# A change to a kernel

A Trainium2 kernel in raw Bass. Each change is traced through the code before it is run; then its result is given, and at the end why.

## The inputs

The reference program's inputs, by name, type and shape:

~~~text
L0_attn_x: float32 [2, 1024, 128]
L0_attn_norm_w: float32 [128]
L0_attn_Wq: float32 [128, 128]
L0_attn_Wk: float32 [128, 128]
L0_attn_Wv: float32 [128, 128]
L0_attn_Wqf: float32 [8, 16]
L0_attn_Wkf: float32 [8, 16]
L0_attn_Wout: float32 [256, 128]
L0_ffn_Wgate: float32 [128, 8]
L0_ffn_bgate: float32 [8]
L0_ffn_W1: float32 [8, 128, 256]
L0_ffn_b1: float32 [8, 256]
L0_ffn_W2: float32 [8, 128, 256]
L0_ffn_b2: float32 [8, 256]
L0_ffn_Wg: float32 [8, 256, 256]
L0_ffn_bg: float32 [8, 256]
L0_ffn_Wl: float32 [8, 256, 256]
L0_ffn_bl: float32 [8, 256]
L0_ffn_W3: float32 [8, 256, 128]
L0_ffn_b3: float32 [8, 128]
~~~

## The kernel

This version passes the check below. Parts that the changes do not touch are left out, as marked.

~~~python
from contextlib import ExitStack
import numpy as np
import concourse.bass as bass
from concourse import mybir
ALU = mybir.AluOpType
ACT = mybir.ActivationFunctionType
AX = mybir.AxisListType
F32 = mybir.dt.float32
BF16 = mybir.dt.bfloat16
B, T, D = 2, 1024, 128
H, HD = 16, 8
WINDOW = 64
CH = 128
NC = B * T // CH
GC = 4
NG = NC // GC
GT = GC * CH
UNITS = 4
UD = HD + 1
NF = UD * (UD + 1) // 2
FS = 48
SLOTW = 288
PR = 2 * FS
# ... lines 24 to 28 left out
KR = KP + WINDOW + 2
BIG = -1.0e30
E, F = 8, 256
# ... lines 32 to 34 left out
ROW = D + 2 * E
# ... lines 36 to 39 left out
def constants():
# ... lines 41 to 70 left out
    vals = np.zeros((CH, NC, 2, 2), np.float32)
# ... lines 72 to 85 left out
def build(nc, ins, con, out):
    with ExitStack() as ctx:
        sb = lambda n, s, d=F32: ctx.enter_context(nc.sbuf_tensor(n, s, d))
        sem = lambda n: ctx.enter_context(nc.semaphore(n))
# ... lines 90 to 94 left out
        ident = sb("ident", [128, 128])
# ... lines 96 to 98 left out
        state_t = sb("state_t", [128, 2 * PR])
# ... lines 100 to 119 left out
        kv_tok = sb("kv_tok", [CH, NC, 3, D])
        rest = sb("rest", [D, 3, GT])
        w12_ = sb("w12", [D, E * 2 * F])
        wgl_ = sb("wgl", [128, E * 2 * 2 * F])
# ... lines 124 to 126 left out
        ks_ = sb("ks", [128, 2, 2, H, CH], BF16)
        qas, qs, as_, ks = qas_[0:KR], qas_[0:KR, :, 0], qas_[0:KR, :, 1], ks_[0:KR]
# ... lines 129 to 133 left out
        state = sb("state", [PR, 2, 2, CH])
# ... lines 135 to 154 left out
        vals = sb("vals", [CH, NC, 2, 2])
        before = sb("before", [128, 128], BF16)
        ones = sb("ones", [128, 128], BF16)
        count = sb("count", [128, E])
# ... lines 159 to 163 left out
        onehot = sb("onehot", [CH, 2, E])
        member = sb("member", [CH, E], BF16)
        egap = sb("egap", [CH, 1])
        wsum = sb("wsum", [CH, 1])
        parts2 = sb("parts2", [CH, 2, 2, E])
        place = sb("place", [CH, E])
        placed = sb("placed", [CH, 2, E])
        slotf = sb("slotf", [CH, 2])
        slot = sb("slot", [CH, 2, 2], mybir.dt.uint32)
        routed_row = sb("routed_row", [CH, 2, ROW])
# ... lines 174 to 183 left out
        w12 = w12_[:].rearrange("p (e f) -> p e f", e=E)
        wgl = wgl_[:].rearrange("p (e k f) -> p e k f", e=E, k=2)
        b3 = sb("b3", [128, E, D])
        w3 = sb("w3", [128, E, 2, D])
        biasT = sb("biasT", [128, E, 8])
        bcol = sb("bcol", [128, 4, 8])
        late0 = kv_tok[:].rearrange("p c w d -> p (c w d)")
        wb12 = late0[:, 0:8 * F].rearrange("p (a f) -> p a f", a=4)
        wbgl = late0[:, 8 * F:16 * F].rearrange("p (a k f) -> p a k f", a=2, k=2)
# ... lines 193 to 197 left out
        xin = sb("xin", [CH, 4, ROW])
        mweight = sb("mweight", [CH, 4])
        mrowid = sb("mrowid", [CH, 4], mybir.dt.uint32)
        res = [ks_[:].rearrange("p a w h t -> p (a w h t)").bitcast(F32)[:, 2048 * k:2048 * (k + 1)].rearrange("p (c d) -> p c d", c=NC) for k in range(2)]
# ... lines 202 to 207 stand in the diff
        still_ready = sem("still_ready")
        wstep, wstep_c = sem("wstep"), sem("wstep_c")
        mv_ready, ve_ready, pow_ready, rb_ready, h_ready = (sem(n) for n in ("mv_ready", "ve_ready", "pow_ready", "rb_ready", "h_ready"))
        hps_ready, hT_ready = sem("hps_ready"), sem("hT_ready")
        proj_ready, part0, rest1, part1, part2 = (sem(n) for n in ("proj_ready", "part0", "rest1", "part1", "part2"))
        kv_proj, kv_even, kv_odd = sem("kv_proj"), sem("kv_even"), sem("kv_odd")
        parts_out = [sem(f"parts_out{g}") for g in range(NG)]
# ... lines 215 to 218 left out
        us, ut_done, v1_ready, phik_ready, cross_ready, kv_ready, state_t_ready, state_turned, state_done, state_zeroed = (sem(n) for n in ("us", "ut_done", "v1_ready", "phik_ready", "cross_ready", "kv_ready", "state_t_ready", "state_turned", "state_done", "state_zeroed"))
        st_ready, exp_done, out_ready, evac_done = sem("st_ready"), sem("exp_done"), sem("out_ready"), sem("evac_done")
        t_out, t_cat, cat_copied, wout_ready = (sem(n) for n in ("t_out", "t_cat", "cat_copied", "wout_ready"))
        den_ready, rec_ready, att_ready = (sem(n) for n in ("den_ready", "rec_ready", "att_ready"))
        xaffine, xh_ready, x1_ready, st2_done, mv2_ready, ve2_ready, rstd2_ready, h2_ready = (
            sem(n) for n in ("xaffine", "xh_ready", "x1_ready", "st2_done", "mv2_ready", "ve2_ready", "rstd2_ready", "h2_ready"))
# ... lines 225 to 228 left out
        (r_logit, r_top, r_idx, r_idxf, r_oh, r_member, r_egap, r_ws, r_w, r_w2, r_tmp, r_row, r_place, r_placed, r_slotf, r_slot,
         r_count, pos_ready, staged, scattered) = tuple(sem(n) for n in (
             "r_logit", "r_top", "r_idx", "r_idxf", "r_oh", "r_member", "r_egap", "r_ws", "r_w", "r_w2", "r_tmp", "r_row", "r_place",
             "r_placed", "r_slotf", "r_slot", "r_count", "pos_ready", "staged")) + ([sem("scattered0"), sem("scattered1")],)
        tab, tail_ready, table_ready, padded, first_padded = sem("tab"), sem("tail_ready"), sem("table_ready"), sem("padded"), sem("first_padded")
        e_in = sem("e_in")
# ... lines 235 to 239 left out
        res_in = [sem(f"res_in{g}") for g in range(NG)]
        res_sum, out_sum = sem("res_sum"), sem("out_sum")
        BETWEEN = (((12, 128), (12, 128), (6, 512), (7, 512)), ((0, 0), (6, 128), (6, 512), (0, 0)))
        TX, X2, X1, G, L, Y = SQ, ST, A, (OUT0, OUT1), (KV, TR), PHI
        def slot32(tile, h):
            lo = 128 * (h // 4 % 2) + 32 * (h % 4)
            return tile[:, h // 8, lo:lo + 32]
        def values16(tile, lo, hi):
            return tile.rearrange("p a (r x) -> p a r x", r=2)[:, :, :, 0:128].rearrange("p a r (g f) -> p a r g f", f=32)[:, :, :, :, lo:hi]
        def folded(c):
            return c % (T // CH) != T // CH - 1, c - c // (T // CH)
        def run_steps(engine, step, places=()):
# ... lines 252 to 260 left out
            for j in range(-2, NT + 1):
                for d in places:
                    if 0 <= j + d < NT:
                        expert_of(j + d)
# ... lines 265 to 271 stand in the diff
        def part_of(g, t, part):
            if t == 1:
                return kp[:, part, bass.ds(g * GT + WINDOW, GT)]
# ... lines 275 to 280 stand in the diff
                row = engine.value_load(tail_i[0:1, e:e + 1], min_val=0, max_val=E * REGION - CH)
                engine.dma_start(routed[bass.ds(row, CH), :], padrows[:]).then_inc(padded, 16)
        block = ctx.enter_context(nc.Block())
        @block.sync
        def _(sp):
            for g in range(NG):
                sp.dma_start(x_all[:, g * GC:(g + 1) * GC], x_dram[:, g * GC:(g + 1) * GC]).then_inc(x_in[g], 16)
            for dst, src in ((wfeat[:, 0, :], ins["WqfT"]), (wfeat[:, 1, :], ins["WkfT"]), (blockdiag[:], con["blockdiag"]), (wqT[:], ins["WqT"])):
                sp.dma_start(dst, src).then_inc(f_in, 16)
            for p in range(2):
                sp.dma_start(qs[KP:KR, p], con["qrows"]).then_inc(s_in, 16)
                sp.dma_start(as_[KP:KR, p], con["arows"]).then_inc(s_in, 16)
                for w in range(2):
                    sp.dma_start(ks[KP:KR, p, w], con["krows"]).then_inc(s_in, 16)
            for dst, name in ((minus_ident, "minus_ident"), (sums, "sums"), (epslin, "epslin")):
                sp.dma_start(dst[:].rearrange("r a f -> r (a f)") if name == "sums" else dst[:], con[name]).then_inc(c_in, 16)
            def router_in():
                for dst, name in ((iota8, "iota8"), (region0, "region0"), (vals[:].rearrange("p c k w -> p (c k w)"), "vals"), (before, "before"), (ones, "ones"),
                                  (padrows, "padrows"), (tiles, "tiles"), (count, "region0")):
                    sp.dma_start(dst[:], con[name]).then_inc(r_in, 16)
                sp.dma_start(wout[:, 0, :], ins["Wout"][0:D, :]).then_inc(r_in, 16)
                sp.dma_start(wout[:, 1, :], ins["Wout"][D:2 * D, :]).then_inc(r_in, 16)
                sp.dma_start(wgate[:], ins["Wgate"]).then_inc(r_in, 16)
                sp.dma_start(bgate[:], ins["bgate"].rearrange("(a e) -> a e", a=1).to_broadcast([128, E])).then_inc(r_in, 16)
            def write_parts(g):
                sp.wait_ge(part2, 3 * (g + 1))
                for p in range(3):
                    sp.dma_start(qa_parts[p, :, :, :, g * GT:(g + 1) * GT].rearrange("d a h t -> h d a t"),
                                 qa[:, :, p, g * GT:(g + 1) * GT]).then_inc(parts_out[g], 16)
                    lo = WINDOW + g * GT if g else 0
                    sp.dma_start(k_parts[2 - p, :, :, lo:WINDOW + (g + 1) * GT].rearrange("d h t -> h d t"),
                                 kp[:, p, lo:WINDOW + (g + 1) * GT]).then_inc(parts_out[g], 16)
# ... lines 313 to 316 left out
            def load_keys(c, p, w, landed):
                for s, qp, kpp, n in RUNS:
                    lo = c * CH + w * WINDOW
                    sp.dma_start(ks[HD * s:HD * (s + n), p, w],
                                 k_parts[kpp:kpp + n, :, :, lo:lo + CH].rearrange("s d h t -> (s d) h t")).then_inc(landed, 16)
            def load_stack(c):
# ... lines 323 to 326 left out
                if p == 0:
                    sp.dma_start(ks[ROW_VALID:ROW_VALID + 1, p, 0], con["valid"][c:c + 1]).then_inc(keys0_in[p], 16)
# ... lines 329 to 335 left out
            router_in()
            write_parts(0)
            sp.wait_ge(parts_out[0], 16 * WRITES)
            sp.wait_ge(s_in, 16 * 8)
# ... lines 340 to 361 stand in the diff
            def load_tile(j, k):
                if j >= 4:
                    sp.wait_ge(tx_ready, j - 3)
                    sp.wait_ge(meta_copied, j - 3)
# ... lines 366 to 370 left out
                if j >= E:
# ... lines 372 to 374 left out
                    sp.dma_start(wb12[:, k, :], w12[:, bass.ds(e, 1), :].rearrange("p a f -> p (a f)")).then_inc(wb12_in[k], 16)
            for j in range(4):
                load_tile(j, j)
            sp.wait_ge(e_in, 16 * N_E)
# ... lines 379 to 388 left out
            for g in range(NG):
                sp.dma_start(res[0][:, g * GC:(g + 1) * GC], half_of_results(0)[:, g * GC:(g + 1) * GC]).then_inc(res_in[g], 16)
            for g in range(NG):
                sp.wait_ge(out_sum, g + 1)
                sp.dma_start(out.rearrange("b (c p) d -> p (b c) d", p=CH)[:, g * GC:(g + 1) * GC], x_all[:, g * GC:(g + 1) * GC]).then_inc(done, 16)
            sp.wait_ge(done, 16 * NG)
        @block.tensor
        def _(pe):
            mm = nc.tensor.matmul
            def keep_running(times, cols):
                for _ in range(times):
                    mm(ps[:, PHI, 0:cols], still[:, 0:128], still[:, 0:cols], start=True, stop=True)
            def weights_folded():
                pe.wait_ge(f_in, 16 * N_F)
                mm(ps[:, KV, 0:D], wfeat[:, 0, :], wfeat[:, 1, :], start=True, stop=True).then_inc(wstep, 1)
                pe.wait_ge(wstep_c, 1)
                mm(ps[:, PHI, 0:D], wqT[:], mblk[:], start=True, stop=True).then_inc(wstep, 1)
            def transposes(g):
                pe.wait_ge(h_ready, g + 1)
                if not isinstance(g, int) or g:
                    pe.wait_ge(hT_ready, g)
                for cc in range(GC):
                    t = nc.tensor.transpose(ps[:, TR, cc * CH:(cc + 1) * CH], h_tok[:, cc, :], ident[:])
                t.then_inc(hps_ready, 1)
            def group(g, last):
                pe.wait_ge(hT_ready, g + 1)
                if not g:
                    pe.wait_ge(w_in, 16 * N_W)
                for t, w in enumerate((wq[:], wkv[:, 0, :], wa[:])):
                    if not isinstance(g, int) or g:
                        pe.wait_ge(rest1, 3 * (g - 1) + t + 1)
                    if not g and t == 2:
                        weights_folded()
                        pe.wait_ge(wstep_c, 2)
                    mm(ps[:, SQ + t, :], w, hT[:, bass.ds(g * GT + WINDOW, GT)], start=True, stop=True).then_inc(proj_ready, 1)
# ... lines 424 to 432 stand in the diff
                       start=True, stop=True).then_inc(kv_proj, 1)
            pe.wait_ge(still_ready, 1)
            keep_running(18, 512)
# ... lines 436 to 438 left out
            for g in range(NG):
                group(g, g == NG - 1)
            pe.wait_ge(kv_even, NC // 2)
            pe.wait_ge(kv_odd, NC // 2)
            pe.wait_ge(rest1, 3 * NG)
# ... lines 444 to 459 stand in the diff
                        pe.wait_ge(r_logit, c - 2)
                    for k in range(2):
                        nc.tensor.transpose(ps[:, TR, k * CH:(k + 1) * CH], linT[:, 1 - p, k, :], ident[:])
                    for k in range(2):
                        t = nc.tensor.transpose(ps[:, TR, (2 + k) * CH:(3 + k) * CH], winT[:, 1 - p, k, :], ident[:])
                    t.then_inc(t_out, 1)
                if u == 1 and (has[1] or has[2]):
                    if has[1]:
                        pe.wait_ge(att_ready, c)
# ... lines 469 to 475 stand in the diff
                        for k in range(2):
                            t = nc.tensor.transpose(ps[:, TR, k * CH:(k + 1) * CH], att[:, k * H:(k + 1) * H].rearrange("p h d -> p (h d)"), ident[:])
                    if has[2]:
                        pe.wait_ge(h2_ready, c - 1)
                        t = nc.tensor.transpose(ps[:, TR, 2 * CH:3 * CH], h2[:, p, :], ident[:])
# ... lines 481 to 487 stand in the diff
                        t = mm(ps[:, TR, 384:384 + D], catT[:, 1, :], wout[:, 1, :], start=False, stop=True)
                    if has[2]:
# ... lines 490 to 497 stand in the diff
                    pe.wait_ge(keys0_in[p], (QUARTER + 16 * (1 - p)) * (i + 1))
                    pe.wait_ge(win_in[p], QUARTER * (i + 1))
                if not isinstance(n, int) or n:
                    pe.wait_ge(max_done, n)
# ... lines 502 to 511 stand in the diff
                    pe.wait_ge(lin_in[p], QUARTER * (n // (2 * UNITS) + 1))
                    pe.wait_ge(keys1_in[p], QUARTER * (n // (2 * UNITS) + 1))
                if not isinstance(n, int) or n:
                    pe.wait_ge(square_done, n)
                for g in range(4):
                    t = mm(ps[:, A, g * CH:(g + 1) * CH], ks[:, p, 1, 4 * u + g, :], as_[:, p, 4 * u + g, :], start=True, stop=True)
                t.then_inc(a_ready, 1)
                if u % 2 == 0:
                    if n:
                        pe.wait_ge(phisq_done, n // 2)
                    for r in range(2):
                        t = mm(ps[0:PR, PHI, :], sums[:, r, :], as_[:, p, 4 * (u + r):4 * (u + r) + 4, :], start=r == 0, stop=r == 1)
                    t.then_inc(phi_ready, 1)
            def chunk(c, p, i):
                later, kf = folded(c)
                for u in range(UNITS):
# ... lines 528 to 530 left out
                        window_scores(n + 1, u + 1, p, i)
                    elif c < NC - 1:
                        window_scores(n + 1, 0, 1 - p, i + p)
                    if c and u:
# ... lines 535 to 546 stand in the diff
                        pe.wait_ge(exp_done, n)
                    for hh in range(8):
                        h = 8 * hf + hh
                        mm(ps[:, ST, hh * WINDOW:(hh + 1) * WINDOW], ks[:, p, j, h, :], qs[:, p, h, j * WINDOW:(j + 1) * WINDOW],
                           start=(hh == 0), stop=False, skip_group_check=True)
                    for hh in range(8):
                        t = mm(ps[:, ST, hh * WINDOW:(hh + 1) * WINDOW],
                               (modd if hh % 2 else mhigh)[:, u % 2, hh // 2:hh // 2 + 1].to_broadcast([128, 128]), minus_ident[:],
# ... lines 555 to 562 left out
                    bank = OUT0 + pair % 2
                    if u % 2 == 0:
# ... lines 565 to 567 left out
                        if c % (T // CH):
                            pe.wait_ge(state_done, folded(c - 1)[1] + 1)
                        elif c:
                            pe.wait_ge(state_zeroed, 1)
                        for g in range(4):
                            t = mm(ps[32 * g:32 * g + 32, bank, 0:CH], state[:, c % 2, j, 32 * g:32 * g + 32], phiq[:, pair % 2, g, :],
# ... lines 574 to 592 left out
                    for hh in range(8):
                        g, r = hh % 4, hh // 4
                        at = CH + hf * WINDOW
# ... lines 596 to 606 left out
            pe.wait_ge(x1_ready, NC)
            pe.wait_ge(r_count, NC)
            keep_running(30, 512)
            pe.wait_ge(e_in, 16 * N_E)
            def flat(ap):
                return ap.rearrange("p a f -> p (a f)")
            def step(j, k, turn, expert):
# ... lines 614 to 639 left out
                if on(2):
# ... lines 641 to 643 left out
                    nc.tensor.transpose(ps[:, TX, 0:CH], xin[:, (k + 2) % 4, 0:D], ident[:]).then_inc(tx_ready, 1)
                if on(0):
# ... lines 646 to 658 left out
                    for h in range(2):
                        for r in range(2):
                            t = mm(ps[:, L[h], 0:CH], w[:, r, F + h * 128:F + (h + 1) * 128], z[:, q, r, :],
# ... lines 662 to 665 left out
        def _(act):
            a_ = nc.scalar.activation
            act.dma_start(ident[:], con["ident"]).then_inc(i_in, 16)
            act.dma_start(norm_w[:], ins["norm_w"].rearrange("(d a) -> d a", a=1)).then_inc(n_in, 16)
            for dst, src in ((wq[:], ins["Wq"]), (wkv[:, 0, :], ins["Wk"]), (wkv[:, 1, :], ins["Wv"])):
                act.dma_start(dst, src).then_inc(w_in, 16)
            act.wait_ge(n_in, 16)
            def normed(g):
                act.wait_ge(hps_ready, g + 1)
                a_(hT[:, bass.ds(g * GT + WINDOW, GT)], ps[:, TR, :], ACT.Copy, scale=norm_w[:, 0:1]).then_inc(hT_ready, 1)
            def group(g, last):
                for t in range(3):
                    if not g and t == 2:
                        act.wait_ge(wstep, 2)
                        nc.scalar.mul(wa[:], ps[:, PHI, 0:D], 0.5).then_inc(wstep_c, 1)
                    act.wait_ge(proj_ready, 3 * g + t + 1)
                    a_(part_of(g, t, 0), ps[:, SQ + t, :], ACT.Copy, scale=float(HD) ** -0.5 if t == 0 else 1.0).then_inc(part0, 1)
                for t in range(3):
                    act.wait_ge(rest1, 3 * g + t + 1)
                    nc.scalar.copy(part_of(g, t, 1), rest[:, t, :]).then_inc(part1, 1)
                if not last:
# ... lines 687 to 693 stand in the diff
            def gap_exp(r):
                act.wait_ge(r_top, r + 1)
                a_(egap[:], top[:, 0:1], ACT.Exp, scale=-1.0, bias=top[:, 1:2]).then_inc(r_egap, 1)
            def post(c, u):
# ... lines 698 to 700 left out
                if u == 0 and has[1]:
                    if c > 1:
                        act.wait_ge(x1_ready, c - 1)
                    a_(xh[:], x_all[:, c - 1, :], ACT.Identity, scale=xscale[:, c - 1:c], bias=xbias[:, c - 1:c]).then_inc(xh_ready, 1)
                if u == 1 and (has[1] or has[2]):
                    lo, hi = (0 if has[1] else 2), (3 if has[2] else 2)
                    act.wait_ge(t_cat, c)
                    nc.scalar.copy(catT[:, lo:hi].rearrange("p k t -> p (k t)"), ps[:, TR, lo * CH:hi * CH]).then_inc(cat_copied, 1)
                if u == 3 and has[2] and c >= NC:
                    gap_exp(c - 2)
            def squares(n, u):
                act.wait_ge(a_ready, n + 1)
                if not isinstance(n, int) or n > 1:
                    act.wait_ge(out_ready, n - 1)
                a_(amat[:, u % 2].rearrange("p g t -> p (g t)"), ps[:, A, :], ACT.Square).then_inc(square_done, 1)
                if u % 2 == 0:
                    act.wait_ge(phi_ready, n // 2 + 1)
                    a_(phiq[:, n // 2 % 2].rearrange("p g t -> p (g t)"), ps[0:PR, PHI, :], ACT.Square).then_inc(phisq_done, 1)
            def chunk(c, p):
                later, kf = folded(c)
                for u in range(UNITS):
# ... lines 722 to 726 left out
                    a_(pmat[:, u % 2].rearrange("p g t -> p (g t)"), ps[:, ST, :], ACT.Exp).then_inc(exp_done, 1)
                    if later and u == 2:
                        act.wait_ge(kv_ready, 2 * kf + 2)
                        if kf:
                            act.wait_ge(state_turned, kf)
                        nc.scalar.copy(state_t[:], ps[:, KV, 0:2 * PR]).then_inc(state_t_ready, 1)
                    if later and u == 3:
# ... lines 734 to 740 stand in the diff
                        bank, a = OUT0 + pair % 2, u // 2
                        act.wait_ge(out_ready, n + 1)
                        if c > 1:
                            act.wait_ge(t_out, c - 1)
                        nc.scalar.copy(linT[:, p, a, :], ps[:, bank, 0:CH])
                        nc.scalar.copy(winT[:, p, :, a * WINDOW:(a + 1) * WINDOW],
                                       ps[:, bank, CH:2 * CH].rearrange("p (k t) -> p k t", k=2)).then_inc(evac_done, 1)
# ... lines 748 to 754 left out
            act.wait_ge(e_in, 16 * N_E)
            def step(j, k, turn, expert):
                on = lambda d: 0 <= j + d < NT
                half = lambda h: slice(h * 128, (h + 1) * 128)
# ... lines 759 to 764 left out
                if on(2):
# ... lines 766 to 768 left out
                    nc.scalar.copy(xT[:, k % 2, :], ps[:, TX, 0:CH]).then_inc(xT_copied, 1)
# ... lines 770 to 783 left out
            for g in range(NG):
                act.dma_start(res[1][:, g * GC:(g + 1) * GC], half_of_results(1)[:, g * GC:(g + 1) * GC]).then_inc(res_in[g], 16)
        @block.vector
        def _(dve):
            v = nc.vector
            v.memset(still[:], 0.0).then_inc(still_ready, 1)
            v.memset(hT[:, 0:WINDOW], 0.0).then_inc(settled, 1)
            var = mv[:, :, 1]
            def statistics(g):
                at = slice(g * GC, (g + 1) * GC)
# ... lines 794 to 802 left out
                v.tensor_scalar(vareps[:, 1, at], var[:, at], 1.0 + EPS_RMS, EPS_RMS * EPS_LN, ALU.mult, ALU.add).then_inc(ve_ready, 1)
            def residual_affine():
                dve.wait_ge(pow_ready, NG + 1)
                v.scalar_tensor_tensor(out=xbias[:], in0=mv[:, :, 0], scalar=-1.0, in1=rstd[:], op0=ALU.mult, op1=ALU.mult)
                v.tensor_scalar(xscale[:], rstd[:], 1.0, None, ALU.add).then_inc(xaffine, 1)
            def weights_masked():
                dve.wait_ge(f_in, 16 * N_F)
                dve.wait_ge(wstep, 1)
                v.tensor_tensor(mblk[:], ps[:, KV, 0:D], blockdiag[:], ALU.mult).then_inc(wstep_c, 1)
            def key_features(c, p):
                later, kf = folded(c)
                if c < 2:
                    dve.wait_ge(kv_even, (NC if c else GC) // 2)
                    dve.wait_ge(kv_odd, (NC if c else GC) // 2)
                if later:
# ... lines 818 to 820 left out
                    v.tensor_copy(u_tok[:, :, 1:UD].rearrange("p (a g r) d -> p a r g d", a=2, g=4),
                                  kv_tok[:, c, 0, :].rearrange("p (a r g d) -> p a r g d", a=2, r=2, g=4)).then_inc(us, 1)
                if later:
                    dve.wait_ge(us, kf * 2 + 1)
                    v.tensor_reduce(usum[:], u_tok[:], AX.X, ALU.add).then_inc(us, 1)
                    dve.wait_ge(us, kf * 2 + 2)
                    v.scalar_tensor_tensor(out=ut[:], in0=u_tok[:], scalar=2.0, in1=usum[:].to_broadcast([CH, H, UD]),
                                           op0=ALU.mult, op1=ALU.subtract).then_inc(ut_done, 1)
                    dve.wait_ge(ut_done, kf + 1)
                    v.tensor_tensor(phik[:, p, :, 0:UD], ut[:], u_tok[:], ALU.mult).then_inc(phik_ready, 1)
            def rows(g):
# ... lines 832 to 834 left out
                for cc in range(GC):
                    at = g * GC + cc
                    t = v.tensor_scalar(h_tok[:, cc, :], x_all[:, at, :], mv[:, at, 0:1], rboth[:, at:at + 1], ALU.subtract, ALU.mult)
                t.then_inc(h_ready, 1)
            def group(g, last):
                if not last:
                    rows(g + 1)
                for t in range(3):
# ... lines 843 to 846 left out
                        dve.wait_ge(part2, 3 * g)
                    v.scalar_tensor_tensor(out=rest[:, t, :], in0=ps[:, SQ + t, :], scalar=float(HD) ** -0.5 if t == 0 else 1.0,
                                           in1=part_of(g, t, 0), op0=ALU.mult, op1=ALU.subtract).then_inc(rest1, 1)
                dve.wait_ge(part1, 3 * g + 1)
# ... lines 851 to 857 stand in the diff
                statistics(g)
            dve.wait_ge(zeroed, 7)
            group(0, False)
            key_features(0, 0)
            for g in range(1, NG):
                group(g, g == NG - 1)
            residual_affine()
            dve.wait_ge(c_in, 16 * N_C)
            def weights_row(r):
                n, b = r + 1, r % 2
                dve.wait_ge(r_egap, n)
                v.tensor_scalar(wsum[:], egap[:], 1.0, None, ALU.add).then_inc(r_ws, 1)
                dve.wait_ge(r_ws, n)
                v.reciprocal(vals[:, r, 0, 0:1], wsum[:]).then_inc(r_w, 1)
                dve.wait_ge(r_w, n)
                v.tensor_tensor(vals[:, r, 1, 0:1], vals[:, r, 0, 0:1], egap[:], ALU.mult).then_inc(r_w2, 1)
                dve.wait_ge(r_w2, n)
                v.tensor_tensor(parts2[:], onehot[:].rearrange("p k (a e) -> p k a e", a=1).to_broadcast([CH, 2, 2, E]),
                                vals[:, r].to_broadcast([CH, 2, 2, E]), ALU.mult).then_inc(r_tmp, 1)
                dve.wait_ge(r_tmp, n)
# ... lines 878 to 889 stand in the diff
                v.tensor_reduce(slotf[:], placed[:], AX.X, ALU.add).then_inc(r_slotf, 1)
                dve.wait_ge(r_slotf, n)
                if r > 1:
                    dve.wait_ge(scattered[r % 2], 32 * (r // 2))
                v.tensor_copy(slot[:, r % 2, :], slotf[:]).then_inc(r_slot, 1)
            def post(c, u, p, i):
                if c == 1 and u == 0:
                    dve.wait_ge(r_in, 16 * N_R)
                has = [0 <= c - k < NC for k in range(4)]
                tr = ps[:, TR, :].rearrange("p (h f) -> p h f", f=16)
                z3 = zrec[:].rearrange("p (h a) -> p h a", a=1)
                if u == 0 and has[1]:
                    dve.wait_ge(t_out, c)
                    v.tensor_tensor(z3, tr[:, :, HD:UD], epslin[:].rearrange("p (h a) -> p h a", a=1), ALU.add).then_inc(den_ready, 1)
                    dve.wait_ge(den_ready, c)
                    v.reciprocal(zrec[:], zrec[:]).then_inc(rec_ready, 1)
# ... lines 906 to 908 left out
                    v.tensor_tensor(att[:], tr[:, :, 0:HD], zrec[:].to_broadcast([CH, 2 * H, HD]), ALU.mult).then_inc(att_ready, 1)
                if u == 0 and has[2]:
                    dve.wait_ge(rstd2_ready, c - 1)
                    if c > 3:
# ... lines 913 to 923 stand in the diff
                    dve.wait_ge(wout_ready, c)
                    if has[2]:
                        v.tensor_tensor(logit[:], ps[:, TR, 0:E], bgate[:], ALU.add).then_inc(r_logit, 1)
                    if has[1]:
                        dve.wait_ge(xh_ready, c)
                        v.tensor_tensor(xc, ps[:, TR, 384:384 + D], xh[:], ALU.add).then_inc(x1_ready, 1)
                    if has[2]:
                        dve.wait_ge(r_logit, n)
                        if c > 2:
                            dve.wait_ge(r_egap, n - 1)
                        v.max(top[:], logit[:]).then_inc(r_top, 1)
                    if has[1]:
                        dve.wait_ge(x1_ready, c)
# ... lines 937 to 948 left out
                    if has[1]:
                        dve.wait_ge(mv2_ready, c)
                        v.tensor_scalar(ve2[:], mv2[:, 1:2], EPS_LN, None, ALU.add).then_inc(ve2_ready, 1)
                    if has[2]:
                        dve.wait_ge(r_idxf, n)
                        if c > 2:
                            dve.wait_ge(r_placed, n - 1)
                            dve.wait_ge(r_row, n - 1)
                        v.tensor_tensor(onehot[:], iota8[:].rearrange("p (a e) -> p a e", a=1).to_broadcast([CH, 2, E]),
                                        topf[:].to_broadcast([CH, 2, E]), ALU.is_equal).then_inc(r_oh, 1)
                        dve.wait_ge(r_oh, n)
# ... lines 960 to 968 stand in the diff
                    dve.wait_ge(st_ready, n - 1)
                v.tensor_reduce(mrow[:, b], ps[:, SQ, :].rearrange("p (a k) -> p a k", k=CH), AX.X, ALU.max).then_inc(max_done, 1)
                dve.wait_ge(max_done, n + 1)
                v.tensor_copy(modd[WINDOW:, b], mhigh[WINDOW:, b]).then_inc(modd_ready, 1)
                v.tensor_tensor(modd[0:WINDOW, b], mrow[WINDOW:, b], mhigh[WINDOW:, b], ALU.subtract).then_inc(modd_ready, 1)
                dve.wait_ge(modd_ready, 2 * n + 2)
                v.tensor_tensor(mhigh[WINDOW:, b], mrow[0:WINDOW, b], mhigh[0:WINDOW, b], ALU.subtract).then_inc(mstack_ready, 1)
            def chunk(c, p, i):
                later, kf = folded(c)
# ... lines 978 to 996 left out
            dve.wait_ge(r_count, NC)
            v.scalar_tensor_tensor(out=tail_i[:], in0=region0[0:1, :], scalar=float(CH), in1=count[0:1, :],
                                   op0=ALU.add, op1=ALU.max).then_inc(tail_ready, 1)
# ... lines 1000 to 1017 left out
            dve.wait_ge(e_in, 16 * N_E)
            def flat(ap):
                return ap.rearrange("p a f -> p (a f)")
            def step(j, k, turn, expert):
                on = lambda d: 0 <= j + d < NT
                half = lambda h: slice(h * 128, (h + 1) * 128)
                if on(-1):
# ... lines 1025 to 1027 left out
                    for h in range(2):
                        dve.wait_ge(silu_done, 2 * (j - 1) + h + 1)
                        dve.wait_ge(l_ready, 2 * (j - 1) + h + 1)
                        v.scalar_tensor_tensor(out=o[:, q, h, :], in0=ps[:, L[h], 0:CH], scalar=bcol[:, m, 6 + h:7 + h], in1=sg[:, q, h, :],
                                               op0=ALU.add, op1=ALU.mult).then_inc(o_ready, 1)
# ... lines 1033 to 1063 left out
            for g in range(NG):
                at = slice(g * GC, (g + 1) * GC)
# ... lines 1066 to 1070 left out
        def _(pool):
# ... lines 1072 to 1074 left out
            q.memset(kp[:, :, 0:WINDOW], 0.0).then_inc(zeroed, 1)
            pool.wait_ge(zeroed, 3)
            q.memset(values16(v1[:].rearrange("p k w a x -> p (k w a) x"), HD, UD), 1.0).then_inc(zeroed, 1)
            for g in range(NG):
                at = slice(g * GC, (g + 1) * GC)
                pool.wait_ge(ve_ready, g + 1)
                q.tensor_tensor(rboth[:, at], vareps[:, 1, at], minus_half[:, at], ALU.pow).then_inc(pow_ready, 1)
                if g == 0:
                    q.memset(state[:], 0.0).then_inc(zeroed, 1)
                    q.memset(phik[:], 0.0).then_inc(zeroed, 1)
                    q.memset(u_tok[:, :, 0:1], 1.0).then_inc(zeroed, 1)
            for g in range(NG):
# ... lines 1087 to 1089 left out
                if g == 0:
                    q.tensor_scalar(vareps[:, 0, :], mv[:, :, 1], EPS_LN, None, ALU.add).then_inc(rb_ready, 1)
                    pool.wait_ge(rb_ready, 1)
                    q.tensor_tensor(rstd[:], vareps[:, 0, :], minus_half[:], ALU.pow).then_inc(pow_ready, 1)
            def cross_products(c, p, part):
                if part == 0:
                    pool.wait_ge(us, folded(c)[1] * 2 + 1)
                at = UD
# ... lines 1098 to 1104 left out
            def values(c, p):
                if c > 1:
                    pool.wait_ge(out_ready, UNITS * (c - 1))
                if c < 2:
                    pool.wait_ge(kv_even, (NC if c else GC) // 2)
                    pool.wait_ge(kv_odd, (NC if c else GC) // 2)
                for w in range(2):
                    t = q.tensor_copy(values16(v1[:, p, w], 0, HD), kv_tok[:, c, 2 - w, :].rearrange("p (a r g d) -> p a r g d", a=2, r=2, g=4))
                t.then_inc(v1_ready, 1)
            def scatter(b, k):
                q.indirect_dma_start(routed, bass.IndirectOffsetOnAxis(slot[:, b, k:k + 1], 0), routed_row[:, b, :], None).then_inc(scattered[b], 16)
            def stage(r):
                if r > 1:
                    pool.wait_ge(scattered[r % 2], 32 * (r // 2))
                pool.wait_ge(h2_ready, r + 1)
                q.tensor_copy(routed_row[:, r % 2, 0:D], h2[:, r % 2, :]).then_inc(staged, 1)
            def scatter_first(r):
                pool.wait_ge(r_slot, r + 1)
                pool.wait_ge(r_row, r + 1)
# ... lines 1124 to 1126 left out
                scatter(r % 2, 0)
            def post(c, u, p, i):
                has = [0 <= c - k < NC for k in range(4)]
                if u == 0 and 0 <= c - 4 < NC - 3:
                    scatter(p, 1)
                if u == 1 and has[3] and c - 3 < NC - 2:
                    stage(c - 3)
                if u == 3 and has[1]:
                    pool.wait_ge(ve2_ready, c)
# ... lines 1136 to 1143 stand in the diff
                    scatter(p, 1)
            def chunk(c, p, i):
                for u in range(UNITS):
                    n = c * UNITS + u
# ... lines 1148 to 1150 left out
                    if u >= 2 and c < NC - 1 and folded(c + 1)[0]:
# ... lines 1152 to 1154 left out
                    if u == 0 and c == T // CH - 1:
                        pool.wait_ge(inter_done, 2 * c)
                        q.memset(state[:, (c + 1) % 2], 0.0).then_inc(state_zeroed, 1)
# ... lines 1158 to 1168 left out
            pool.wait_ge(e_in, 16 * N_E)
            pool.wait_ge(v1_ready, NC)
            def step(j, k, turn, expert):
                if E <= j + 1 < NT:
                    if j + 1 >= E + 2:
                        pool.wait_ge(l_ready, 2 * j)
                    q.tensor_copy(wbgl[:, (k + 1) % 2].rearrange("p k f -> p (k f)"),
                                  wgl[:, bass.ds(expert(1), 1)].rearrange("p a k f -> p (a k f)")).then_inc(wbgl_ready, 1)
# ... lines 1177 to 1184 left out
def kernel(**inputs):
# ... lines 1186 to 1196 left out
    feed, ins, cin = {}, {}, {}
# ... lines 1198 to 1205 left out
~~~

## The check

Each version is built for the chip and then run in the instruction-level simulator with its race detector on. The run must end, and the outputs must be finite and agree with the reference within bounds. A version can fail by a data race, a semaphore race, a deadlock, NaN or inf, wrong values, a read of memory that it has not written, or a refusal by the build. The simulator fills memory that was never written with NaN and refuses most reads of bytes that still belong to an earlier tile.

## Change 1, to the kernel above

~~~diff
--- before.py
+++ after.py
@@ -202,6 +202,7 @@
         ps = ctx.enter_context(nc.psum_tensor("ps", [128, 8, 512], F32))
         still = sb("still", [128, 512], BF16)
         SQ, ST, A, OUT0, OUT1, PHI, KV, TR = range(8)
+        KV_BANKS = (OUT0, OUT1, PHI, KV)
         i_in, n_in, w_in, f_in, c_in, r_in, s_in = (sem(n) for n in ("i_in", "n_in", "w_in", "f_in", "c_in", "r_in", "s_in"))
         x_in = [sem(f"x_in{g}") for g in range(NG)]
         zeroed = sem("zeroed")
@@ -265,7 +266,7 @@
                 step(j, j % 4, lambda d: (j + d) // 4, lambda d: expert_of(j + d))
                 known.pop(j - 3, None)
         x_dram = ins["x"].rearrange("b (c p) d -> p (b c) d", p=CH)
-        N_W, N_F, N_C, N_R, N_E = 3, 4, 3, 12, 10
+        N_W, N_F, N_C, N_R, N_E = 3, 4, 3, 12, 18
         WRITES = 6
         QUARTER = 16 * len(RUNS)
         split = lambda n: ins[n].rearrange("(a e) f -> a e f", a=1).to_broadcast([128, E, ins[n].shape[1]])
@@ -275,6 +276,8 @@
             return qa[:, t // 2, part, bass.ds(g * GT, GT)]
         def half_of_results(k):
             return results[k * N:(k + 1) * N, :].rearrange("(p c) d -> p c d", p=CH)
+        def positions_of(r):
+            return ps[:, TR if r < NC - 3 else ST, 384:384 + 2 * E]
         def pad_regions(engine):
             engine.wait_ge(tail_ready, 1)
             for e in range(E):
@@ -340,22 +343,25 @@
             load_stack(0)
             write_parts(1)
             load_stack(1)
-            for g in range(2, NG):
-                write_parts(g)
             sp.wait_ge(r_in, 16 * N_R)
             sp.dma_start(routed[0:E * REGION, :].rearrange("(e r) w -> r e w", e=E)[0:CH],
                          padrows[:].rearrange("p (a w) -> p a w", a=1).to_broadcast([CH, E, ROW])).then_inc(first_padded, 16)
-            for g in range(1, NG):
-                sp.wait_ge(parts_out[g], 16 * WRITES)
-            pieces = [(w12[:, :, 0:F], ins["W1"].rearrange("e d f -> d e f"), e_in), (w12[:, :, F:], ins["W2"].rearrange("e d f -> d e f"), e_in)] + [
-                (wgl[:, :, k, lo:lo + F], ins[n][:, k * 128:(k + 1) * 128, :].rearrange("e d f -> d e f"), e_in)
-                for k in range(2) for lo, n in ((0, "Wg"), (F, "Wl"))] + [
-                (w3[:, :, k, :], ins["W3"][:, k * 128:(k + 1) * 128, :].rearrange("e d f -> d e f"), e_in) for k in range(2)] + [
-                (b3[:], split("b3"), e_in), (biasT[:], ins["biasT"].rearrange("p (e c) -> p e c", e=E), e_in)]
+            halves = (slice(0, E // 2), slice(E // 2, E))
+            pieces = [(w12[:, h, lo:lo + F], ins[n][h].rearrange("e d f -> d e f")) for lo, n in ((0, "W1"), (F, "W2")) for h in halves] + [
+                (wgl[:, h, k, lo:lo + F], ins[n][h, k * 128:(k + 1) * 128, :].rearrange("e d f -> d e f"))
+                for k in range(2) for lo, n in ((0, "Wg"), (F, "Wl")) for h in halves] + [
+                (w3[:, h, k, :], ins["W3"][h, k * 128:(k + 1) * 128, :].rearrange("e d f -> d e f")) for k in range(2) for h in halves] + [
+                (b3[:], split("b3")), (biasT[:], ins["biasT"].rearrange("p (e c) -> p e c", e=E))]
+            first = NC - len(pieces) // 2 - 1
             for c in range(2, NC):
+                if c == GC:
+                    for g in range(1, NG):
+                        sp.wait_ge(parts_out[g], 16 * WRITES)
                 load_stack(c)
-                for dst, src, got in pieces[c - 3:c - 2] if c >= 3 else ():
-                    sp.dma_start(dst, src).then_inc(got, 16)
+                if c < GC:
+                    write_parts(c)
+                for dst, src in pieces[2 * (c - first):2 * (c - first) + 2] if c >= first else ():
+                    sp.dma_start(dst, src).then_inc(e_in, 16)
             sp.dma_start(routed[E * REGION:E * REGION + CH, :], padrows[:]).then_inc(padded, 16)
             for p in range(2):
                 sp.wait_ge(scattered[p], 16 * NC)
@@ -424,9 +430,9 @@
                 if not last:
                     transposes(g + 1)
                 for cc in range(GC):
-                    bank, lo = OUT0 + cc % 2, g * GT + cc * CH
-                    if not isinstance(g, int) or g or cc > 1:
-                        pe.wait_ge((kv_even, kv_odd)[cc % 2], (GC * g + cc) // 2)
+                    bank, lo = KV_BANKS[cc], g * GT + cc * CH
+                    if g:
+                        pe.wait_ge((kv_even, kv_odd)[cc % 2], (GC * (g - 1) + cc) // 2 + 1)
                     mm(ps[:, bank, 0:2 * D], hT[:, lo + WINDOW:lo + WINDOW + CH], wkv[:].rearrange("p a d -> p (a d)"),
                        start=True, stop=True)
                     mm(ps[:, bank, 2 * D:3 * D], hT[:, lo:lo + CH], wkv[:, 1, :],
@@ -444,16 +450,15 @@
             pe.wait_ge(c_in, 16 * N_C)
             def positions(r):
                 pe.wait_ge(r_member, r + 1)
-                mm(ps[:, TR, 384:384 + E], before[:], member[:], start=True, stop=True)
-                mm(ps[:, TR, 392:392 + E], ones[:], member[:], start=True, stop=True).then_inc(pos_ready, 1)
+                at = positions_of(r)
+                mm(at[:, 0:E], before[:], member[:], start=True, stop=True)
+                mm(at[:, E:2 * E], ones[:], member[:], start=True, stop=True).then_inc(pos_ready, 1)
             def post(c, u, p):
                 has = [0 <= c - k < NC for k in range(4)]
                 if c == 1 and u == 0:
                     pe.wait_ge(r_in, 16 * N_R)
                 if u == 0 and has[1]:
                     pe.wait_ge(evac_done, 2 * c)
-                    if c < NC and folded(c - 1)[0]:
-                        pe.wait_ge(state_done, folded(c - 1)[1] + 1)
                     if c > 1:
                         pe.wait_ge(x1_ready, c - 1)
                     if c > 2:
@@ -469,7 +474,6 @@
                     else:
                         pe.wait_ge(x1_ready, NC)
                         pe.wait_ge(r_logit, c - 2)
-                        pe.wait_ge(r_count, c - 2)
                     if has[3] and c - 3 < NC - 2:
                         positions(c - 3)
                     if has[1]:
@@ -481,7 +485,7 @@
                     t.then_inc(t_cat, 1)
                 if u == 2 and (has[1] or has[2]):
                     pe.wait_ge(cat_copied, c)
-                    if has[3] and c - 3 < NC - 2:
+                    if has[3] and c < NC:
                         pe.wait_ge(r_count, c - 2)
                     if has[1]:
                         mm(ps[:, TR, 384:384 + D], catT[:, 0, :], wout[:, 0, :], start=True, stop=False)
@@ -490,8 +494,7 @@
                         t = mm(ps[:, TR, 0:E], catT[:, 2, :], wgate[:], start=True, stop=True)
                     t.then_inc(wout_ready, 1)
                 if u == 3 and has[2] and c >= NC:
-                    if has[1]:
-                        pe.wait_ge(x1_ready, c)
+                    pe.wait_ge(r_count, c - 2)
                     positions(c - 2)
             def window_scores(n, u, p, i):
                 if u == 0:
@@ -502,10 +505,9 @@
                 j, hf = u // 2, u % 2
                 for hh in range(8):
                     h = 8 * hf + hh
-                    for z in range(0, WINDOW, 32):
-                        r, at = WINDOW * (hh % 2) + z, j * WINDOW + z
-                        t = mm(ps[r:r + 32, SQ, (hh // 2) * CH:(hh // 2 + 1) * CH], qs[:, p, h, at:at + 32], ks[:, p, j, h, :],
-                               start=True, stop=True)
+                    r = WINDOW * (hh % 2)
+                    t = mm(ps[r:r + WINDOW, SQ, (hh // 2) * CH:(hh // 2 + 1) * CH], qs[:, p, h, j * WINDOW:(j + 1) * WINDOW],
+                           ks[:, p, j, h, :], start=True, stop=True)
                 t.then_inc(sq_ready, 1)
             def linear_scores(n, u, p):
                 if u == 0:
@@ -535,12 +537,8 @@
                         post(c, u, p)
                     if later and u == 3:
                         pe.wait_ge(state_t_ready, kf + 1)
-                        if c:
-                            pe.wait_ge(x1_ready, c)
-                        if c > 1:
-                            pe.wait_ge(r_logit, c - 1)
                         for a in range(2):
-                            t = nc.tensor.transpose(ps[0:PR, TR, a * CH:(a + 1) * CH], state_t[:, a * PR:(a + 1) * PR], ident[:])
+                            t = nc.tensor.transpose(ps[0:PR, OUT0, (2 + a) * CH:(3 + a) * CH], state_t[:, a * PR:(a + 1) * PR], ident[:])
                         t.then_inc(state_turned, 1)
                     pe.wait_ge(mstack_ready, n + 1)
                     if n:
@@ -687,7 +685,7 @@
                     normed(g + 1)
                 for cc in range(0, GC, 2):
                     act.wait_ge(kv_proj, g * GC + cc + 1)
-                    nc.scalar.copy(kv_tok[:, g * GC + cc].rearrange("p w d -> p (w d)"), ps[:, OUT0, 0:3 * D]).then_inc(kv_even, 1)
+                    nc.scalar.copy(kv_tok[:, g * GC + cc].rearrange("p w d -> p (w d)"), ps[:, KV_BANKS[cc], 0:3 * D]).then_inc(kv_even, 1)
             normed(0)
             for g in range(NG):
                 group(g, g == NG - 1)
@@ -734,7 +732,7 @@
                         act.wait_ge(state_turned, kf + 1)
                         if c:
                             act.wait_ge(inter_done, 2 * c)
-                        nc.scalar.copy(state[:, (c + 1) % 2].rearrange("p a x -> p (a x)"), ps[0:PR, TR, 0:2 * CH]).then_inc(state_done, 1)
+                        nc.scalar.copy(state[:, (c + 1) % 2].rearrange("p a x -> p (a x)"), ps[0:PR, OUT0, 2 * CH:4 * CH]).then_inc(state_done, 1)
                     if c < NC - 1 or u < 3:
                         squares(n + 1, (u + 1) % 4)
                     if u % 2:
@@ -851,7 +849,7 @@
                 v.tensor_tensor(part_of(g, 0, 2), rest[:, 0, :], part_of(g, 0, 1), ALU.subtract).then_inc(part2, 1)
                 for cc in range(1, GC, 2):
                     dve.wait_ge(kv_proj, g * GC + cc + 1)
-                    v.tensor_copy(kv_tok[:, g * GC + cc].rearrange("p w d -> p (w d)"), ps[:, OUT1, 0:3 * D]).then_inc(kv_odd, 1)
+                    v.tensor_copy(kv_tok[:, g * GC + cc].rearrange("p w d -> p (w d)"), ps[:, KV_BANKS[cc], 0:3 * D]).then_inc(kv_odd, 1)
             statistics(0)
             rows(0)
             for g in range(1, NG):
@@ -878,12 +876,36 @@
                 if r > 1:
                     dve.wait_ge(scattered[b], 32 * (r // 2))
                 v.tensor_tensor(routed_row[:, b, D:].rearrange("p (w e) -> p w e", w=2), parts2[:, 0], parts2[:, 1], ALU.add).then_inc(r_row, 1)
+            def places_and_row(r):
+                n, b = r + 1, r % 2
+                dve.wait_ge(pos_ready, n)
+                v.tensor_tensor(place[:], positions_of(r)[:, 0:E], count[:], ALU.add).then_inc(r_place, 1)
+                dve.wait_ge(r_egap, n)
+                v.tensor_scalar(wsum[:], egap[:], 1.0, None, ALU.add).then_inc(r_ws, 1)
+                dve.wait_ge(r_place, n)
+                v.tensor_tensor(placed[:], onehot[:], place[:].rearrange("p (a e) -> p a e", a=1).to_broadcast([CH, 2, E]),
+                                ALU.mult).then_inc(r_placed, 1)
+                dve.wait_ge(r_ws, n)
+                v.reciprocal(vals[:, r, 0, 0:1], wsum[:]).then_inc(r_w, 1)
+                dve.wait_ge(r_placed, n)
+                v.tensor_reduce(slotf[:], placed[:], AX.X, ALU.add).then_inc(r_slotf, 1)
+                dve.wait_ge(r_w, n)
+                v.tensor_tensor(vals[:, r, 1, 0:1], vals[:, r, 0, 0:1], egap[:], ALU.mult).then_inc(r_w2, 1)
+                dve.wait_ge(r_slotf, n)
+                dve.wait_ge(scattered[b], 32 * (r // 2))
+                v.tensor_copy(slot[:, b, :], slotf[:]).then_inc(r_slot, 1)
+                dve.wait_ge(r_w2, n)
+                v.tensor_tensor(parts2[:], onehot[:].rearrange("p k (a e) -> p k a e", a=1).to_broadcast([CH, 2, 2, E]),
+                                vals[:, r].to_broadcast([CH, 2, 2, E]), ALU.mult).then_inc(r_tmp, 1)
+                v.tensor_tensor(count[:], positions_of(r)[:, E:2 * E], count[:], ALU.add).then_inc(r_count, 1)
+                dve.wait_ge(r_tmp, n)
+                v.tensor_tensor(routed_row[:, b, D:].rearrange("p (w e) -> p w e", w=2), parts2[:, 0], parts2[:, 1], ALU.add).then_inc(r_row, 1)
             def places(r):
                 n = r + 1
                 dve.wait_ge(pos_ready, n)
-                v.tensor_tensor(place[:], ps[:, TR, 384:384 + E], count[:], ALU.add).then_inc(r_place, 1)
+                v.tensor_tensor(place[:], positions_of(r)[:, 0:E], count[:], ALU.add).then_inc(r_place, 1)
                 dve.wait_ge(r_place, n)
-                v.tensor_tensor(count[:], ps[:, TR, 392:392 + E], count[:], ALU.add).then_inc(r_count, 1)
+                v.tensor_tensor(count[:], positions_of(r)[:, E:2 * E], count[:], ALU.add).then_inc(r_count, 1)
                 v.tensor_tensor(placed[:], onehot[:], place[:].rearrange("p (a e) -> p a e", a=1).to_broadcast([CH, 2, E]),
                                 ALU.mult).then_inc(r_placed, 1)
                 dve.wait_ge(r_placed, n)
@@ -913,11 +935,16 @@
                         dve.wait_ge(staged, c - 3)
                     v.tensor_scalar(h2[:, p, :], x_all[:, c - 2, :], mv2[:, 0:1], rstd2[:, 0:1],
                                     ALU.subtract, ALU.mult).then_inc(h2_ready, 1)
-                if u == 0 and has[3] and c - 3 < NC - 2:
+                if u == 0 and has[3] and c < NC:
                     weights_row(c - 3)
+                if u == 0 and c == NC + 1:
+                    places_and_row(c - 3)
                 if u == 1 and has[3] and c - 3 < NC - 2:
-                    dve.wait_ge(cat_copied, c)
+                    if c < NC:
+                        dve.wait_ge(cat_copied, c)
                     places(c - 3)
+                    if c == NC:
+                        weights_row(c - 3)
                 if u == 2 and (has[1] or has[2]):
                     n = c - 1
                     xc = x_all[:, c - 1, :] if has[1] else None
@@ -960,9 +987,8 @@
                         if c > 2:
                             dve.wait_ge(pos_ready, n - 1)
                         v.tensor_tensor(member[:], onehot[:, 0], onehot[:, 1], ALU.add).then_inc(r_member, 1)
-                if u == 3 and has[2] and c >= NC:
-                    places(c - 2)
-                    weights_row(c - 2)
+                if u == 3 and c == NC + 1:
+                    places_and_row(c - 2)
             def maxima(n, b):
                 dve.wait_ge(sq_ready, n + 1)
                 if n > 1:
@@ -1136,8 +1162,8 @@
                     q.tensor_tensor(rstd2[:], ve2[:], minus_half[:, 0:1], ALU.pow).then_inc(rstd2_ready, 1)
                 if u == (2 if c == NC else 3) and has[3] and c - 3 < NC - 2:
                     scatter_first(c - 3)
-                    if c == NC:
-                        scatter(1 - p, 1)
+                if u == 3 and c == NC:
+                    scatter(1 - p, 1)
                 if u == 3 and has[2] and c >= NC:
                     stage(c - 2)
                     scatter_first(c - 2)
~~~

### Trace

1. The hunks, in order.
- `KV_BANKS = (OUT0, OUT1, PHI, KV)`: four PSUM banks (3, 4, 5, 6) for the K/V projection instead of two.
- `N_E` goes from 10 to 18.
- `positions_of(r)`: router positions in TR for r < 13, in ST for r = 13, 14, 15, columns 384:400.
- SP: expert weights loaded in halves, two pieces per chunk from `first`; `write_parts(2)`, `write_parts(3)` and the `parts_out` waits move into the chunk loop.
- PE group: bank per `cc`, new wait on `kv_even`/`kv_odd`.
- PE `positions` and `post`: several `state_done`, `r_count`, `x1_ready` waits altered.
- `window_scores`: one 64-row matmul for two 32-row ones, bank SQ.
- State transposes: TR to OUT0 columns 256:512, two waits dropped; ACT's state copy follows.
- ACT and DVE K/V copies read `KV_BANKS[cc]`.
- DVE: new `places_and_row`; `weights_row` and `places` rescheduled for the tail.
- Pool: second scatter of row 13 moves from u=2 to u=3 at c=16.

2. K/V banks. Can group 0 overwrite PHI or KV while the folded weights still sit there? `weights_folded` puts products in KV, then PHI. DVE reads KV and makes `wstep_c` 1; ACT reads PHI after `wstep` 2 and makes it 2. PE holds `pe.wait_ge(wstep_c, 2)` before the t=2 projection, ahead of the cc loop. Both banks are free.

For g=1 the waits are (0+cc)//2+1: cc=0 even≥1, cc=1 odd≥1, cc=2 even≥2, cc=3 odd≥2. These are exactly group 0's copies of the same banks. For g=3, cc=3: 11//2+1 = 6, the odd copy of group 2's cc=3. After the groups, both counts must reach 8 before chunks use these banks. Closed.

3. Expert pieces: w12 4, wgl 8, w3 4, b3 and biasT 2, total 18 = `N_E`. `first` = 16-9-1 = 6; c=6 takes 0:2, c=14 takes 16:18, c=15 an empty slice. All 18 are issued, and consumers wait for 288, the full total, so no partial count is trusted. `w12[:, h, lo:lo+F]` is [128,4,256], matching `ins[n][h]` rearranged; the wgl and w3 slices match likewise.

4. Do chunks 2 and 3 read `k_parts` before it is written? Group 0 writes columns 0:576. Chunk 3, w=1 reads from 3*128+64 = 448 to 576. It fits exactly, and `parts_out[0]` was waited. Group 1 writes from 576 on, so no overlap. Chunk 4 reads from 512, but `c == GC` first waits for `parts_out[1..3]`, whose writes were issued at c=1, 2 and 3.

Could SP block? `load_stack(2)` may wait for chunk 0, and `write_parts(2)` now stands behind it. The PE groups wait on `rest1`, `kv_even` and the like, and no printed compute instruction waits for `parts_out`. Some load_stack and buffer lines are left out; nothing printed makes a cycle. If the weights share bytes with `qa` or `kp`, the first piece at c=6 still follows all `parts_out` waits.

5. `window_scores`: output partitions start at 0 or 64, M=64, free size 128, each with start=True and no accumulation. The Trainium skill's tensor page puts column positions at 0/32/64/96 and has matmuls complete in program order, so `sq_ready` on the last one covers all eight. The same 64 queries land on the same rows as before. Legal, same values.

6. State transposes at u=3 write OUT0. Is ACT still reading OUT0 for pair 0 of that chunk? The evacuation reads `OUT0 + pair % 2` at u=1, and at u=2 ACT issues `nc.scalar.copy(state_t[:]...)` with `state_t_ready`. PE waits `state_t_ready >= kf+1`. ACT is strict FIFO per the Trainium skill's tensor page, and the linT copy already relies on the following winT increment. The evacuation is therefore behind PE. At u=2 and 3 the running pair is in OUT1.

Next, can chunk c+1's u=0 write OUT0 while ACT copies the state out? The first printed write to the bank stands after `pe.wait_ge(state_done, folded(c - 1)[1] + 1)`. Every `later` chunk has a successor with c % 8 != 0, so that wait exists; c=7 and c=15 transpose nothing. The transposes clear has_written bits over bank OUT0 in quadrants 0 to 2, but pair 0 is complete and the next pair starts afresh. Closed.

7. The removed TR waits. `state_done` before the u=0 transposes guarded only TR's state data, now absent. `x1_ready`/`r_logit` at u=3 guarded TR against the state transposes; post(c+1, 0) still waits `x1_ready` c, and u=0 writes TR no earlier than that.

At c=15, u=2 PE waits `r_count` 13, so row 12's TR reads are over. At c=16, row 13 lives in ST, so dropping `r_count` at u=2 exposes nothing. DVE's dropped `cat_copied` at c=16 matters only for an ACT/DVE collision in TR; `places(13)` reads ST.

8. ST in the tail. Last ACT reader: the Exp of unit 63. PE waits `evac_done` 32 at c=16, u=0, and that copy follows the Exp on ACT. So positions(13) at u=1 is safe. positions(14) at c=16, u=3 waits `r_count` 14; positions(15) at c=17 waits 15. These equal the number of preceding rows. Before the expert stage reuses ST as X2, PE waits `r_count` 16. In `places_and_row` the count read follows a wait on `r_place`, so both ST reads are over.

9. Router schedule. weights_row covers r=0..12 at u=0 and r=13 at c=16, u=1; `places_and_row` takes 14 and 15. No row is missed or doubled. Inside it each dependent DVE pair is separated by a semaphore: r_place to placed, r_placed to slotf, r_ws to reciprocal, r_w to the product, r_w2 to parts2, r_tmp to the row, r_slotf to slot. The vector page's warning about same-engine read-after-write is met. `count` for r=15 is ordered through PE's `r_count` 15 and `pos_ready` 16.

Is `egap` overwritten early? gap_exp(14) needs `r_top` 15, issued at c=16, u=2 after weights_row(13). gap_exp(15) needs `r_top` 16, after places_and_row(14). `onehot` for r=15 waits `r_placed` and `r_row` 15, both made at c=17, u=0.

10. Does the tail deadlock? Pool at c=16, u=3 issues rstd2, row 13's second scatter, stage(14), then waits for `r_slot` 15. DVE makes that at c=17, u=0, needing rstd2_ready 16 (Pool's earlier instruction), `staged` 14 (stage(13), c=16 u=1), `pos_ready` 15, `r_egap` 15 and scattered[0] ≥ 224. The last is seven even rows times two scatters; row 12's second went out at c=16, u=0. PE's positions(14) needs r_member 15 and r_count 14, both DVE at c=16. For r=15, scattered[1] ≥ 224 needs row 13's second scatter, issued at c=16, u=3 before Pool's `r_slot` wait. The final counts are 256 each, as SP expects. No cycle.

11. No fault follows from the printed lines. The riskiest new access is the state transpose into OUT0 beside the attention output; `state_t_ready` after the evacuation on ACT, and `state_done` before the next write, close it. The residual doubt is in left-out lines around load_stack and shared buffers, where a hang or race could hide. The forecast is a pass.

Verdict before the run: it passes the check (chance of passing: 83 in 100).

### Result

The version passed the check. It also gave the right result on a Trainium2 chip.

## Why change 1 passed

A near version failed with a data race:

~~~text
PsumBankConflict: PSUM bank conflict (core 0): DVE READ(ps) and the earlier PE WRITE(ps) both use PSUM bank 7, partitions 0-31, and nothing orders them: the earlier instruction is PE instruction #3283 and engine DVE is only synchronized with PE instructions through #3280.
Prior Instruction I-5710 :  PE Matmult wait:S[h2_ready]>=15 out=[dt.float32@ps_set+3840:[[4096, 128], [1, 128]]] in=[dt.float32@ident_set:[[128, 128], [1, 128]], dt.float32@h2_set:[[256, 128], [1, 128]]] start_tensor_calc=True stop_tensor_calc=True is_transpose=True tile_size=(128, 128) tile_position=(0, 0)  update:S[t_cat]++1
[cut]
~~~

From that version to this one:

~~~diff
--- before.py
+++ after.py
@@ -278,5 +278,5 @@
             return results[k * N:(k + 1) * N, :].rearrange("(p c) d -> p c d", p=CH)
         def positions_of(r):
-            return ps[:, TR if r < NC - 2 else ST, 384:384 + 2 * E]
+            return ps[:, TR if r < NC - 3 else ST, 384:384 + 2 * E]
         def pad_regions(engine):
             engine.wait_ge(tail_ready, 1)
@@ -486,5 +486,5 @@
                 if u == 2 and (has[1] or has[2]):
                     pe.wait_ge(cat_copied, c)
-                    if has[3] and c - 3 < NC - 2:
+                    if has[3] and c < NC:
                         pe.wait_ge(r_count, c - 2)
                     if has[1]:
@@ -495,6 +495,5 @@
                     t.then_inc(wout_ready, 1)
                 if u == 3 and has[2] and c >= NC:
-                    if c > NC:
-                        pe.wait_ge(r_count, c - 2)
+                    pe.wait_ge(r_count, c - 2)
                     positions(c - 2)
             def window_scores(n, u, p, i):
~~~

The weakest place is row 13 in the first tail round, c=16. The change makes `dve.wait_ge(cat_copied, c)` conditional on `if c < NC:`, so `places(13)` at u=1 waits only for `pos_ready` 14. `cat_copied` had held DVE behind ACT's copy, hence behind `t_cat` and all of PE's transposes into TR. After `positions(13)`, PE goes straight on to two `att` transposes and the `h2` transpose in TR.

`return ps[:, TR if r < NC - 3 else ST, ...]` keeps this right, since 13 is not below 13: DVE reads ST. The near version had `NC - 2`, leaving row 13 in TR, bank 7.

Its message fits: the PE write waits `S[h2_ready]>=15`, which is c=16. DVE was synchronized only through #3280, likely the `ones` matmul carrying `pos_ready`; #3283 comes three later, after the `att` pair. The DVE instruction is not printed; `places(13)` is likely.

The deciding rule is the message's, and the skill's PSUM page agrees: two engines may not use one bank and quadrant unordered, even at different columns. ST is free because PE waits `evac_done` 32, behind the last Exp on ACT, and `positions(14)` waits `r_count` 14.

The trace in hindsight. Steps 7 and 8 decided it: `places(13)` reads ST, and ST is free by then.

Step 7 is false in "matters only for an ACT/DVE collision in TR". The wait also ordered DVE behind PE's `att` and `h2` transposes, and PE against DVE is the pair the near version's message reports.

Step 4's "issued at c=1, 2 and 3" is false for group 1: `write_parts(1)` stands before the loop, which starts at c=2.

Step 11 ranked the OUT0 state transpose riskiest; the near run points to row 13's bank instead. Steps 4 and 11 left a doubt over unprinted `load_stack` lines; the pass settles it for the check, and the chip run gave the right result.

To carry over. When a wait on another engine's copy is dropped before a PSUM read, list every PE write to that bank and quadrant that the wait also ordered, including writes issued after the matmul being read, and check that each is still ordered with the read or that the data has moved to another bank.
